# Order of the last softmax-maxima split and the attention-output normalisation on the vector engine, around the shared PSUM bank at the end of the score loop

A Trainium2 kernel in raw Bass, reviewed for correctness before it was run.

## The reference

~~~python
import numpy as np
import jax
import jax.numpy as jnp
def _softmax(x, axis=-1):
    return jax.nn.softmax(x, axis=axis)
def _gelu(x):
    return jax.nn.gelu(x, approximate=True)
def _silu(x):
    return jax.nn.silu(x)
def _sigmoid(x):
    return jax.nn.sigmoid(x)
def _layernorm(x, axis=-1, eps=1e-05):
    m = jnp.mean(x, axis=axis, keepdims=True)
    v = jnp.var(x, axis=axis, keepdims=True)
    return (x - m) / jnp.sqrt(v + eps)
def _scatter_add(tgt, idx, src, axis=0):
    return tgt.at[idx].add(src)
def _segment_sum(src, seg, n):
    return jax.ops.segment_sum(src, seg, n)
kernel_name = 'mk_seq_postln_d1_jaxref_r8_59decb'
def setup_inputs(seed: int=0):
    np.random.seed(seed)
    _w = jnp.asarray
    def _L0_attn_setup():
        import jax, jax.numpy as jnp
        import numpy as np
        B, T, D = (2, 256, 512)
        H, KVH = (32, 8)
        HD = D // H
        key = jax.random.key(seed)
        ks = jax.random.split(key, 5)
        s = 0.02
        return {'x': jax.random.normal(ks[0], (B, T, D), dtype=jnp.float32), 'Wq': jax.random.normal(ks[1], (D, D), dtype=jnp.float32) * s, 'bq': jnp.zeros((D,), dtype=jnp.float32), 'Wk': jax.random.normal(ks[2], (D, KVH * HD), dtype=jnp.float32) * s, 'bk': jnp.zeros((KVH * HD,), dtype=jnp.float32), 'Wv': jax.random.normal(ks[3], (D, KVH * HD), dtype=jnp.float32) * s, 'bv': jnp.zeros((KVH * HD,), dtype=jnp.float32), 'Wo': jax.random.normal(ks[4], (D, D), dtype=jnp.float32) * s, 'bo': jnp.zeros((D,), dtype=jnp.float32)}
    _L0_attn_in = _L0_attn_setup()
    def _L0_ffn_setup():
        import jax, jax.numpy as jnp
        import numpy as np
        HIDDEN = 512
        INTER = 1376
        def _ternary_quantize(w):
            scale = jnp.mean(jnp.abs(w))
            return jnp.clip(jnp.round(w / scale), -1.0, 1.0) * scale
        key = jax.random.key(seed)
        kx, kg, ku, kd = jax.random.split(key, 4)
        x = jax.random.normal(kx, (2, 256, HIDDEN), dtype=jnp.float32)
        w_gate = _ternary_quantize(jax.random.normal(kg, (INTER, HIDDEN), dtype=jnp.float32) * 0.02)
        w_up = _ternary_quantize(jax.random.normal(ku, (INTER, HIDDEN), dtype=jnp.float32) * 0.02)
        w_down = _ternary_quantize(jax.random.normal(kd, (HIDDEN, INTER), dtype=jnp.float32) * 0.02)
        return {'x': x, 'w_gate': w_gate, 'w_up': w_up, 'w_down': w_down}
    _L0_ffn_in = _L0_ffn_setup()
    _d = {'L0_attn_x': _L0_attn_in['x'], 'L0_attn_Wq': _L0_attn_in['Wq'], 'L0_attn_bq': _L0_attn_in['bq'], 'L0_attn_Wk': _L0_attn_in['Wk'], 'L0_attn_bk': _L0_attn_in['bk'], 'L0_attn_Wv': _L0_attn_in['Wv'], 'L0_attn_bv': _L0_attn_in['bv'], 'L0_attn_Wo': _L0_attn_in['Wo'], 'L0_attn_bo': _L0_attn_in['bo'], 'L0_ffn_w_gate': _L0_ffn_in['w_gate'], 'L0_ffn_w_up': _L0_ffn_in['w_up'], 'L0_ffn_w_down': _L0_ffn_in['w_down']}
    _x0 = _d['L0_attn_x']
    _d['L0_attn_x'] = jax.random.normal(jax.random.fold_in(jax.random.key(seed), 1), (4, 256, 512), dtype=_x0.dtype)
    del _x0
    return _d
def reference(L0_attn_x, L0_attn_Wq, L0_attn_bq, L0_attn_Wk, L0_attn_bk, L0_attn_Wv, L0_attn_bv, L0_attn_Wo, L0_attn_bo, L0_ffn_w_gate, L0_ffn_w_up, L0_ffn_w_down):
    def _L0_attn_ref(x, Wq, bq, Wk, bk, Wv, bv, Wo, bo):
        import jax, jax.numpy as jnp
        import numpy as np
        B, T, D = (2, 256, 512)
        H, KVH = (32, 8)
        HD = D // H
        b, t, d = x.shape
        h, kvh = (H, KVH)
        hd = d // h
        q = (x @ Wq + bq).reshape(b, t, h, hd).transpose(0, 2, 1, 3)
        k = (x @ Wk + bk).reshape(b, t, kvh, hd).transpose(0, 2, 1, 3)
        v = (x @ Wv + bv).reshape(b, t, kvh, hd).transpose(0, 2, 1, 3)
        rep = h // kvh
        k = jnp.repeat(k, rep, axis=1)
        v = jnp.repeat(v, rep, axis=1)
        scale = 1.0 / np.sqrt(hd).astype(np.float32)
        scores = jnp.einsum('bhqd,bhkd->bhqk', q, k) * scale
        mask = jnp.triu(jnp.full((t, t), -jnp.inf, dtype=scores.dtype), k=1)
        scores = scores + mask
        attn = jax.nn.softmax(scores, axis=-1)
        out = jnp.einsum('bhqk,bhkd->bhqd', attn, v)
        out = out.transpose(0, 2, 1, 3).reshape(b, t, d)
        out = out @ Wo + bo
        return out
    def _L0_ffn_ref(x, w_gate, w_up, w_down):
        import jax, jax.numpy as jnp
        import numpy as np
        HIDDEN = 512
        INTER = 1376
        def _ternary_quantize(w):
            scale = jnp.mean(jnp.abs(w))
            return jnp.clip(jnp.round(w / scale), -1.0, 1.0) * scale
        xf = x.astype(jnp.float32) / 128.0
        gate = jnp.einsum('bsh,ih->bsi', xf, w_gate)
        up = jnp.einsum('bsh,ih->bsi', xf, w_up)
        inter = jax.nn.silu(gate) * up
        inter_q = jnp.trunc(jnp.clip(inter * 128.0, -128.0, 127.0)).astype(jnp.int8)
        down = jnp.einsum('bsi,hi->bsh', inter_q.astype(jnp.float32), w_down)
        out = jnp.trunc(jnp.clip(down * 128.0, -128.0, 127.0)).astype(jnp.int8)
        return out
    x = L0_attn_x
    x = _layernorm(x + _L0_attn_ref(x, L0_attn_Wq, L0_attn_bq, L0_attn_Wk, L0_attn_bk, L0_attn_Wv, L0_attn_bv, L0_attn_Wo, L0_attn_bo), axis=-1)
    x = _layernorm(x + _L0_ffn_ref(x, L0_ffn_w_gate, L0_ffn_w_up, L0_ffn_w_down), axis=-1)
    return x
_drawn_inputs = setup_inputs
def setup_inputs(seed=0):
    import zlib
    import numpy as np
    out = dict(_drawn_inputs(seed))
    spreads = {'L0_attn_bq': (0.0, 0.8),
     'L0_attn_bk': (0.0, 0.8),
     'L0_attn_bv': (0.0, 0.1),
     'L0_attn_bo': (0.0, 0.1)}
    factors = {'L0_attn_Wq': 8.0, 'L0_attn_Wk': 8.0}
    for name, (base, spread) in spreads.items():
        noise = np.random.default_rng([zlib.crc32(name.encode()), seed]).standard_normal(out[name].shape)
        drawn = base * np.exp(spread * noise) if base else spread * noise
        out[name] = jnp.asarray(drawn.astype(out[name].dtype))
    for name, factor in factors.items():
        out[name] = (out[name] * factor).astype(out[name].dtype)
    return out
~~~

## The kernel before

This version deadlocked:

~~~text
DeadlockException: Deadlock detected!
simulate(): machine quiescent with 12 timeline(s) still parked — deadlock:
  core 0 I-115: parked on SemWait { wait: SyncWait { sync_type: semaphore, id: 142, ant_name: Some("max_lo"), wait_mode: sem_ge_imm, wait_value: Some(8), wait_reg: None }, receive_overhead_ns: 0 }
  core 0 I-1802: parked on DeviceAcquire { device: Engine { engine: PE, component: WAIT_STAGE }, role: OTHER, parts: DeviceParts { mask: 65535, mode: 0 } }
  core 0 I-1802: parked on SemWait { wait: SyncWait { sync_type: semaphore, id: 149, ant_name: Some("o_norm"), wait_mode: sem_ge_imm, wait_value: Some(25), wait_reg: None }, receive_overhead_ns: 29 }
  core 0 I-1803: parked on DeviceAcquire { device: Engine { engine: PE, component: WAIT_STAGE }, role: OTHER, parts: DeviceParts { mask: 65535, mode: 0 } }
  core 0 I-1807: parked on DeviceAcquire { device: Engine { engine: PE, component: WAIT_STAGE }, role: OTHER, parts: DeviceParts { mask: 65535, mode: 0 } }
  core 0 I-277: parked on SemWait { wait: SyncWait { sync_type: semaphore, id: 166, ant_name: Some("wd_hi"), wait_mode: sem_ge_imm, wait_value: Some(1), wait_reg: None }, receive_overhead_ns: 35 }
  core 0 I-279: parked on DeviceAcquire { device: Engine { engine: Pool, component: WAIT_STAGE }, role: OTHER, parts: DeviceParts { mask: 65535, mode: 0 } }
  core 0 I-281: parked on DeviceAcquire { device: Engine { engine: Pool, component: WAIT_STAGE }, role: OTHER, parts: DeviceParts { mask: 65535, mode: 0 } }
[cut]
~~~

Parts that the change does not touch are left out, as marked.

~~~python
from contextlib import ExitStack
import concourse.bass as bass
from concourse import mybir
ALU = mybir.AluOpType
ACT = mybir.ActivationFunctionType
AX = mybir.AxisListType
F32 = mybir.dt.float32
F32R = mybir.dt.float32r
BF16 = mybir.dt.bfloat16
I16 = mybir.dt.int16
I32 = mybir.dt.int32
P = 128
WARM_UP = 10
BANK = 512
LN_EPS = 1e-5
MASKED = -1e30
ROUND_TO_INT = 1.5 * 2.0 ** 23
TRUNC_OFFSET = 0.5 - 2.0 ** -13
ABS_12_BITS = 0x7FFFF000
def layer(nc, xT, x_tok, w_qkv, b_qkv, w_o, b_o, w_gate_up, w_down, out):
    D, N = xT.shape
    T = 256
    HD = 16
    H = D // HD
    KV = (w_qkv.shape[1] - D) // 2 // HD
    REP = H // KV
    NB = N // T
    TT = N // P
    C = D // P
    I_TILES = w_down.shape[0]
    HALF = N // 2
    TTH = TT // 2
    STEPS = NB * KV
    UNIT = 4
    UH = UNIT * REP
    KVD = KV * HD
    QKV = D + 2 * KVD
    W4 = 4 * HD
    EXTRA = 3 * HD
    LAG2, LAGV, LAGT = 6, 7, 8
    SCALE = float(HD) ** -0.5
    assert REP == 4 and C == 4 and T == 2 * P and QKV == 768
    ctx = ExitStack()
    with ctx:
        def keep(name, shape, dt):
            return ctx.enter_context(nc.sbuf_tensor(name, shape, dt))
        def sem(name):
            return ctx.enter_context(nc.semaphore(name))
        bank = [ctx.enter_context(nc.psum_tensor(f"bank{i}", [P, BANK], F32)) for i in range(8)]
# ... lines 50 to 59 left out
        def in_turn(stack):
            return lambda name, shape, dt: stack.enter_context(nc.sbuf_tensor(name, shape, dt))
        with ExitStack() as first:
            sb = in_turn(first)
            o_tok = sb("o_tok", [P, TT, D], F32)
            with ExitStack() as attention:
# ... lines 66 to 74 left out
                QT = sb("QT", [P, H // 2, HALF], F32R)
                KT = sb("KT", [P, 2, KV, HALF], F32R)
# ... lines 77 to 136 left out
        TR = H // 2 // 4 + 1
# ... lines 138 to 149 left out
        WO_AT = range(26, 26 + C)
        GU_AT = range(30, 32)
        project_behind = {STEPS + 1 + k: k for k in range(TT - 2)}
        def at(s):
            return s // KV, s % KV, s // KV % (NB // 2)
# ... lines 155 to 160 left out
        PAIRED = (I_TILES - 1) // 2
# ... lines 162 to 172 left out
        def _(sp):
# ... lines 174 to 181 left out
            def maxima(u):
                b, g0 = u * UNIT // KV, u * UNIT % KV
                cols = slice(b % 2 * T, b % 2 * T + T)
                sp.wait_ge(max_lo, u + 1)
                sp.wait_ge(max_hi, u + 1)
                for j in range(2):
                    for r in range(2):
                        row = W4 * j + EXTRA + r
                        sp.dma_start(QT[row:row + 1, 2 * g0:2 * g0 + UH // 2, cols].bitcast(F32),
                                     max_rows[j:UH:2, u % 2, r, :].bitcast(F32)).then_inc(max_in, 16)
            for u in range(STEPS // UNIT - 2):
                maxima(u)
            sp.wait_ge(stack_t, TR * TT)
# ... lines 195 to 200 left out
            weights(1, 1)
            for u in range(STEPS // UNIT - 2, STEPS // UNIT):
                maxima(u)
            with sp.Fori(1, PAIRED) as i:
# ... lines 205 to 283 left out
        def _(pe):
# ... lines 285 to 356 left out
            def transpose_maxima(u):
                pe.wait_ge(max1, UNIT * (u + 1))
                pe.wait_ge(max0, UNIT * (u + 1))
                if o_transposed[0]:
                    pe.wait_ge(o_norm, o_transposed[0])
# ... lines 362 to 366 left out
            def scores_t(s):
                b, g, bh = at(s)
                pe.wait_ge(max_in, 64 * (s // UNIT + 1))
                q = QT[:, 2 * g:2 * g + 2, bh * T:bh * T + T]
                for a in range(2):
# ... lines 372 to 406 left out
            def transpose_ot(tt):
# ... lines 408 to 411 left out
                else:
                    pe.wait_ge(max0, STEPS)
                    pe.wait_ge(max1, STEPS)
                    pe.wait_ge(wo_hi, C)
                    pe.wait_ge(wo_lo, C)
# ... lines 417 to 432 left out
            def transpose_x1(tt):
                pe.wait_ge(x1_done, tt + 1)
                if tt == 0:
                    pe.wait_ge(exp_done, 3 * STEPS)
                    pe.wait_ge(o_out, STEPS)
                if tt >= 4:
                    pe.wait_ge(x1_lo, tt - 3)
# ... lines 440 to 460 left out
            transpose_stacks(2)
            for i in range(STEPS + LAGT):
                if i < STEPS:
                    scores0(i)
                    scores1(i)
                if i and i % UNIT == 0 and i < STEPS:
                    transpose_maxima(i // UNIT - 1)
                    max_transposed[0] = i // UNIT
                if project_behind.get(i):
                    transpose_ot(project_behind[i])
                if LAG2 <= i < STEPS + LAG2:
                    scores_t(i - LAG2)
                if LAGV <= i < STEPS + LAGV:
                    pv(i - LAGV)
                if i == STEPS + LAGT - 1:
                    transpose_x1(0)
                if i >= LAGT:
                    transpose_o(i - LAGT)
                if i == STEPS:
                    transpose_maxima(i // UNIT - 1)
                    max_transposed[0] = i // UNIT
                    transpose_ot(0)
                if i in qkv_behind:
# ... lines 484 to 545 left out
            DOWN = (4, 5, 6, 7)
# ... lines 547 to 549 left out
            for tt in range(TT):
# ... lines 551 to 554 left out
                for t in range(I_TILES):
                    if tt % TTH == 0 and t >= I_TILES - 2:
                        pe.wait_ge(inter_done, 2 * t + 1 + tt // TTH)
                    mm(o, inter_q[:, t, tok], wdh[:, t, :], t == 0, False)
# ... lines 559 to 561 left out
        def _(act):
# ... lines 563 to 592 left out
            def probabilities(e):
                p = probs[:, e % 2]
                for a in range(3):
                    act.wait_ge(st_done, 3 * e + a + 1)
                    if a == 0 and e >= 2:
                        act.wait_ge(pv_done, e - 1)
                    if a < 2:
# ... lines 600 to 602 left out
                        dst = p[:, 1].rearrange("p (c a) q -> p a c q", a=2)
                        src = bank[5][:, :].rearrange("p (a c q) -> p a c q", a=2, c=2)
                    nc.scalar.activation(dst, src, ACT.Exp, scale=SCALE).then_inc(exp_done, 1)
            def copy_o(e):
                act.wait_ge(pv_done, e + 1)
                if e >= 2:
                    act.wait_ge(o_t, e - 1)
                nc.scalar.copy(o_cols[:, e % 2, :], bank[6][:, 0:T]).then_inc(o_out, 1)
            def split_gate_up(slot, free=None):
                if free is not None:
                    act.wait_ge(up_done, free)
                nc.scalar.copy(guh[:, slot], gu_raw[:, slot]).then_inc(gu_hi, 1)
            def deviation(first, last, var, done):
                act.wait_ge(var, last)
                nc.scalar.activation(std[:, first:last], mean_var[:, first:last, 1], ACT.Sqrt,
                                     bias=eps_col[:, 0:1]).then_inc(done, 1)
            stack_hi(0)
            stack_hi(1)
            copy_stacks(0)
            stack_hi(2)
            copy_stacks(1)
            act.wait_ge(x2_in, 16)
            act.wait_ge(kv_done, TTH)
            for c in range(C):
                split_x(c, 1)
            stack_hi(3)
            copy_stacks(2)
            for i in range(STEPS + LAGT):
                if i in project_behind:
                    o_hi(project_behind[i])
                if LAG2 <= i < STEPS + LAG2:
                    probabilities(i - LAG2)
                if i == STEPS + LAGV - 1:
                    deviation(0, TTH, var_done, std_done)
                if LAGV <= i < STEPS + LAGV:
                    copy_o(i - LAGV)
                if i in qkv_behind:
                    stack_hi(qkv_behind[i])
                if i in stacks_behind:
                    copy_stacks(stacks_behind[i])
                if i in WO_AT:
                    if i == WO_AT[0]:
                        act.wait_ge(wo_in, 16)
                    nc.scalar.copy(woh[:, i - WO_AT[0], :], wo_raw[:, i - WO_AT[0], :]).then_inc(wo_hi, 1)
                if i in GU_AT:
                    act.wait_ge(raw_in[i - GU_AT[0]], 32)
                    split_gate_up(i - GU_AT[0])
            def x1_high(tt):
                act.wait_ge(x1_t, tt + 1)
                nc.scalar.copy(x1h[:, :, tt * P:(tt + 1) * P],
                               bank[3 + tt % 4][:, :].rearrange("p (c q) -> p c q", c=C)).then_inc(x1_hi, 1)
            act.wait_ge(o_out, STEPS)
            for tt in range(TT - 2, TT):
                o_hi(tt)
            for tt in range(TTH):
                x1_high(tt)
            deviation(TTH, TT, var_done, std_done)
            for tt in range(TTH, TT):
                x1_high(tt)
            def split_down(t, slot):
                nc.scalar.copy(wdh[:, t, :], wd_raw[:, slot, :]).then_inc(wd_hi, 1)
            def silu_sign(k, unit):
                act.wait_ge(gate_done, unit + 1)
                if not (isinstance(unit, int) and unit < 2):
                    act.wait_ge(inter_done, unit - 1)
                nc.scalar.activation(silu_g[:, k % 2, :], bank[2 * k][:, :], ACT.Silu, scale=1.0 / 128).then_inc(silu_done, 1)
                act.wait_ge(val_done, unit + 1)
                nc.scalar.activation(sign[:, k % 2, :], val[:, k % 2, :], ACT.Sign).then_inc(sign_done, 1)
            act.wait_ge(wo_done, TT)
            for t in range(2):
                split_down(t, t)
            for k in range(4):
                silu_sign(k, k)
                if k % 2:
                    act.wait_ge(raw_in[k // 2], 64)
                    split_gate_up(k // 2, k + 1)
                    split_down(k // 2 + 2, k // 2)
            with act.Fori(1, PAIRED - 1) as i:
                for k in range(4):
                    silu_sign(k, 4 * i + k)
                    if k % 2:
                        act.wait_ge(raw_in[k // 2], 32 * i + 64)
                        split_gate_up(k // 2, 4 * i + (k + 1))
                        split_down(2 * i + (k // 2 + 2), k // 2)
            for k in range(4):
                silu_sign(k, 4 * (PAIRED - 1) + k)
                if k == 1:
                    act.wait_ge(raw_in[0], 32 * (PAIRED + 1))
                    split_gate_up(0, 4 * (PAIRED - 1) + 2)
                    split_down(I_TILES - 1, 0)
            for k in range(2):
                silu_sign(k, 4 * PAIRED + k)
            for tt in range(TT):
                act.wait_ge(dmag_done, tt + 1)
                if tt >= 2:
                    act.wait_ge(var2_done, tt - 1)
                nc.scalar.activation(sign[:, tt % 2, :], bank[4 + tt % 4][:, :], ACT.Sign).then_inc(dsign_done, 1)
                deviation(tt, tt + 1, var2_done, std2_done)
        @block.vector
        def _(dve):
            steps = [0]
            def then(ins, base=0):
                ins.then_inc(dve_step, 1)
                steps[0] += 1
                dve.wait_ge(dve_step, base + steps[0])
            def split_x(c, half):
                dve.wait_ge(x_hi, C * half + c + 1)
                nc.vector.tensor_tensor(xl[:, c, :], x_raw[:, c, :], xh[:, c, :].bitcast(F32), ALU.subtract).then_inc(x_lo, 1)
            for c in range(C):
                dve.wait_ge(w_hi, c + 1)
                nc.vector.tensor_tensor(wl[:, c, :], w_raw[:, c, :], wh[:, c, :].bitcast(F32), ALU.subtract).then_inc(w_lo, 1)
                split_x(c, 0)
            dve.wait_ge(bias_in, 32)
            def bias_qkv(tt):
                par = tt % 2
                if tt >= 2:
                    dve.wait_ge(q_lo, tt - 1)
                    dve.wait_ge(k_lo, tt - 1)
                dve.wait_ge(q_done, tt + 1)
                nc.vector.tensor_tensor(qkv_rows[:, par, 0:D], bank[qkv_banks(tt)[0]][:, :], bqkv_rows[:, 0:D],
                                        ALU.add).then_inc(q_biased, 1)
                dve.wait_ge(kv_done, tt + 1)
                nc.vector.tensor_tensor(qkv_rows[:, par, D:QKV], bank[qkv_banks(tt)[1]][:, 0:2 * KVD], bqkv_rows[:, D:QKV],
                                        ALU.add).then_inc(kv_biased, 1)
                dve.wait_ge(kv_biased, tt + 1)
                nc.vector.tensor_copy(v_ones[:, tt, :, 0:HD],
                                      qkv_rows[:, par, D + KVD:QKV].rearrange("p (h d) -> p h d", d=HD)).then_inc(v_in, 1)
            def copy_stacks(tt):
                if tt == 0:
                    dve.wait_ge(consts, 11)
                for j in copied_by(tt)[1]:
                    dve.wait_ge(stack_t, TR * tt + j + 1)
                    out_of_bank(nc.vector.tensor_copy, tt, j, t_dve, 1)
            def maxima0(s):
                u, v = s // UNIT % 2, s % UNIT
                if s // UNIT >= 2 and v == 0:
                    dve.wait_ge(max_t, s // UNIT - 1)
                dve.wait_ge(s0_done, s + 1)
                nc.vector.tensor_reduce(neg_max[:, u, 0, REP * v:REP * (v + 1)],
                                        bank[0][:, :].rearrange("p (h k) -> p h k", h=REP),
                                        AX.X, ALU.max, negate=True).then_inc(max0, 1)
            def maxima1(s):
                u, v = s // UNIT % 2, s % UNIT
                dve.wait_ge(s1_done, s + 1)
                for a in range(2):
                    ins = nc.vector.tensor_reduce(neg_max[:, u, 1, REP * v + 2 * a:REP * v + 2 * a + 2],
                                                  bank[1 + a][:, :].rearrange("p (h k) -> p h k", h=2),
                                                  AX.X, ALU.max, negate=True)
                ins.then_inc(max1, 1)
            def split_maxima(m):
                dve.wait_ge(max_t, m + 1)
                if m >= 2:
                    dve.wait_ge(max_in, 64 * (m - 1))
                nc.vector.tensor_copy(max_rows[:, m % 2, 0, :], bank[7][0:UH, 0:T]).then_inc(max_hi, 1)
                dve.wait_ge(max_hi, m + 1)
                nc.vector.tensor_tensor(max_rows[:, m % 2, 1, :], bank[7][0:UH, 0:T],
                                        max_rows[:, m % 2, 0, :].bitcast(F32), ALU.subtract).then_inc(max_lo, 1)
            def normalise_o(e):
                b, g, _ = at(e)
                o = bank[7][:, 0:2 * P].rearrange("p (t h r) -> p t h r", t=2, h=REP)
                dve.wait_ge(o_t, e + 1)
                nc.vector.reciprocal(inv_sum[:, :, :], o[:, :, :, HD]).then_inc(sum_inv, 1)
                dve.wait_ge(sum_inv, e + 1)
                nc.vector.tensor_tensor(
                    o_tok[:, 2 * b:2 * b + 2, g * REP * HD:(g + 1) * REP * HD].rearrange("p t (h d) -> p t h d", d=HD),
                    o[:, :, :, 0:HD], inv_sum[:, :, :].unsqueeze(3).to_broadcast([P, 2, REP, HD]),
                    ALU.mult).then_inc(o_norm, 1)
            def o_lo(tt):
                dve.wait_ge(ot_hi, tt + 1)
                nc.vector.tensor_tensor(ol[:, tt % 2].rearrange("p c q -> p (c q)"), bank[ot_bank(tt)][:, :],
                                        oh[:, tt % 2].rearrange("p c q -> p (c q)").bitcast(F32),
                                        ALU.subtract).then_inc(ot_lo, 1)
            def add_residual(tt):
                dve.wait_ge(wo_done, tt + 1)
                dve.wait_ge(x_bo, tt + 1)
                nc.vector.tensor_tensor(x1[:, tt, :], bank[1 + tt % 2][:, :], x1[:, tt, :], ALU.add).then_inc(y_done, 1)
            def attention_moments(tt):
                dve.wait_ge(y_done, tt + 1)
                moments(x1[:, tt, :], tt, var_done)
            def moments(y, n, done):
                then(nc.vector.bn_stats(stats[:, :], y))
                nc.vector.bn_aggr(mean_var[:, n, :], stats[:, :]).then_inc(done, 1)
            def normalise(dst, y, n, done):
                nc.vector.tensor_scalar(dst, y, mean_var[:, n, 0:1], rstd[:, n:n + 1],
                                        ALU.subtract, ALU.mult).then_inc(done, 1)
            def low_x1(n):
                tok = slice(n * P, (n + 1) * P)
                dve.wait_ge(x1_hi, n + 1)
                nc.vector.tensor_tensor(x1l[:, :, tok], bank[3 + n % 4][:, :].rearrange("p (c q) -> p c q", c=C),
                                        x1h[:, :, tok].bitcast(F32), ALU.subtract).then_inc(x1_lo, 1)
            bias_qkv(0)
            bias_qkv(1)
            copy_stacks(0)
            bias_qkv(2)
            copy_stacks(1)
            bias_qkv(3)
            copy_stacks(2)
            for i in range(STEPS + LAGT):
                if i < STEPS:
                    maxima0(i)
                if i and i % UNIT == 0 and i <= STEPS:
                    split_maxima(i // UNIT - 1)
                if i in project_behind:
                    o_lo(project_behind[i])
                if i < STEPS:
                    maxima1(i)
                if i == STEPS + LAGT - 2:
                    dve.wait_ge(std_done, 1)
                    then(nc.vector.reciprocal(rstd[:, 0:TTH], std[:, 0:TTH]))
                    normalise(x1[:, 0, :], x1[:, 0, :], 0, x1_done)
                if i >= LAGT:
                    normalise_o(i - LAGT)
                if i == STEPS + LAGT - 2:
                    normalise(x1[:, 1, :], x1[:, 1, :], 1, x1_done)
                if i in qkv_behind:
                    bias_qkv(qkv_behind[i])
                if i in stacks_behind:
                    copy_stacks(stacks_behind[i])
                if i - 1 in project_behind and project_behind[i - 1] < TT - 3:
                    add_residual(project_behind[i - 1])
                    attention_moments(project_behind[i - 1])
            for tt in range(2, TTH):
                normalise(x1[:, tt, :], x1[:, tt, :], tt, x1_done)
            o_lo(TT - 2)
            o_lo(TT - 1)
            add_residual(TT - 3)
            for tt in range(TTH):
                low_x1(tt)
            attention_moments(TT - 3)
            for tt in range(TT - 2, TT):
                add_residual(tt)
                attention_moments(tt)
            dve.wait_ge(std_done, 2)
            then(nc.vector.reciprocal(rstd[:, TTH:TT], std[:, TTH:TT]))
            for tt in range(TTH, TT):
                normalise(x1[:, tt, :], x1[:, tt, :], tt, x1_done)
            for tt in range(TTH, TT):
                low_x1(tt)
            def magnitude(k, src):
                return nc.vector.tensor_scalar(mag[:, k, :].bitcast(I32), src.bitcast(I32), ABS_12_BITS, None,
                                               ALU.bitwise_and)
            def floor_magnitude(k, base=0):
                then(nc.vector.tensor_scalar(floor_mag[:, k, :], mag[:, k, :], TRUNC_OFFSET, 128.0, ALU.subtract, ALU.min), base)
            def quantise(k, t, unit, base=0):
                dve.wait_ge(up_done, unit + 1)
                dve.wait_ge(silu_done, unit + 1)
                nc.vector.tensor_tensor(val[:, k % 2, :], silu_g[:, k % 2, :], bank[2 * k + 1][:, :], ALU.mult).then_inc(val_done, 1)
                dve.wait_ge(val_done, unit + 1)
                then(magnitude(k % 2, val[:, k % 2, :]), base)
                floor_magnitude(k % 2, base)
                dve.wait_ge(sign_done, unit + 1)
                then(nc.vector.tensor_tensor(q_int[:, k % 2, :], floor_mag[:, k % 2, :], sign[:, k % 2, :], ALU.mult), base)
                nc.vector.tensor_scalar(inter_q[:, t, k % 2 * HALF:(k % 2 + 1) * HALF], q_int[:, k % 2, :], 127.0, 128.0,
                                        ALU.min, ALU.mult).then_inc(inter_done, 1)
            for k in range(4):
                quantise(k, k // 2, k)
            before = steps[0]
            PER_PAIR = 4 * 3
            with dve.Fori(1, PAIRED - 1) as i:
                for k in range(4):
                    quantise(k, 2 * i + k // 2, 4 * i + k, PER_PAIR * i - PER_PAIR)
            assert steps[0] == before + PER_PAIR
            steps[0] = before + PER_PAIR * (PAIRED - 2)
            for k in range(4):
                quantise(k, 2 * (PAIRED - 1) + k // 2, 4 * (PAIRED - 1) + k)
            for k in range(2):
                quantise(k, I_TILES - 1, 4 * PAIRED + k)
            for tt in range(TT):
                k = tt % 2
                dve.wait_ge(down_done, tt + 1)
                magnitude(k, bank[4 + tt % 4][:, :]).then_inc(dmag_done, 1)
                dve.wait_ge(dmag_done, tt + 1)
                floor_magnitude(k)
                dve.wait_ge(dsign_done, tt + 1)
                then(nc.vector.tensor_tensor(q_int[:, k, :], floor_mag[:, k, :], sign[:, k, :], ALU.mult))
                if tt >= 2:
                    dve.wait_ge(stored[k], 16 * (tt // 2))
                then(nc.vector.scalar_tensor_tensor(out=y[:, k, :], in0=q_int[:, k, :], scalar=127.0, in1=x1[:, tt, :],
                                                    op0=ALU.min, op1=ALU.add))
                moments(y[:, k, :], tt, var2_done)
                dve.wait_ge(std2_done, tt + 1)
                then(nc.vector.reciprocal(rstd[:, tt:tt + 1], std[:, tt:tt + 1]))
                normalise(y[:, k, :], y[:, k, :], tt, out_done)
def kernel(L0_attn_x, L0_attn_Wq, L0_attn_bq, L0_attn_Wk, L0_attn_bk, L0_attn_Wv, L0_attn_bv, L0_attn_Wo, L0_attn_bo,
           L0_ffn_w_gate, L0_ffn_w_up, L0_ffn_w_down):
    import numpy as np
    import concourse.bacc as bacc
    from concourse.bass_utils import run_bass_kernel_spmd
    x = np.asarray(L0_attn_x)
    batches, tokens, width = x.shape
    x_tok = x.reshape(batches * tokens, width)
    gate, up, down = (np.asarray(w) for w in (L0_ffn_w_gate, L0_ffn_w_up, L0_ffn_w_down))
    inner = gate.shape[0]
    tiles = -(-inner // P)
    chunks = width // P
    def inner_tiles(w):
        padded = np.zeros((tiles * P, width), w.dtype)
        padded[:inner] = w
        return padded.reshape(tiles, P, chunks, P).transpose(0, 3, 2, 1)
    down_t = np.zeros((tiles * P, width), down.dtype)
    down_t[:inner] = down.T
    arrays = {
        "xT": x_tok.T,
        "x_tok": x_tok,
        "w_qkv": np.concatenate([np.asarray(w) for w in (L0_attn_Wq, L0_attn_Wk, L0_attn_Wv)], axis=1),
        "b_qkv": np.concatenate([np.asarray(b) for b in (L0_attn_bq, L0_attn_bk, L0_attn_bv)]),
        "w_o": np.asarray(L0_attn_Wo),
        "b_o": np.asarray(L0_attn_bo),
        "w_gate_up": np.stack([inner_tiles(gate), inner_tiles(up)], axis=2),
        "w_down": down_t.reshape(tiles, P, width),
    }
    arrays = {name: np.ascontiguousarray(a) for name, a in arrays.items()}
    nc = bacc.Bacc("TRN2", target_bir_lowering=False, num_devices=1)
    args = [nc.dram_tensor(name, a.shape, mybir.dt.from_np(a.dtype), kind="ExternalInput").ap() for name, a in arrays.items()]
    args.append(nc.dram_tensor("out", x_tok.shape, mybir.dt.from_np(x_tok.dtype), kind="ExternalOutput").ap())
    layer(nc, *args)
    got = run_bass_kernel_spmd(nc, [arrays], core_ids=[0]).results[0]["out"]
    return got.reshape(x.shape)
~~~

## The change

The kernel runs one post-LN attention and ternary-FFN layer as a hand-synchronised software pipeline, in which bank 7 alternates between transposed attention outputs and transposed row maxima. At step `STEPS` the PE transposes output 24 before it transposes the maxima of the last unit. The change gives the vector engine the same order for that one step: it normalises output 24 first and then splits the last unit's maxima into high and low parts. All earlier units keep the split near the top of the step.

~~~diff
--- before.py
+++ after.py
@@ -799,9 +799,9 @@
             copy_stacks(2)
             for i in range(STEPS + LAGT):
                 if i < STEPS:
                     maxima0(i)
-                if i and i % UNIT == 0 and i <= STEPS:
+                if i and i % UNIT == 0 and i < STEPS:
                     split_maxima(i // UNIT - 1)
                 if i in project_behind:
                     o_lo(project_behind[i])
                 if i < STEPS:
@@ -811,8 +811,10 @@
                     then(nc.vector.reciprocal(rstd[:, 0:TTH], std[:, 0:TTH]))
                     normalise(x1[:, 0, :], x1[:, 0, :], 0, x1_done)
                 if i >= LAGT:
                     normalise_o(i - LAGT)
+                if i == STEPS:
+                    split_maxima(i // UNIT - 1)
                 if i == STEPS + LAGT - 2:
                     normalise(x1[:, 1, :], x1[:, 1, :], 1, x1_done)
                 if i in qkv_behind:
                     bias_qkv(qkv_behind[i])
~~~

## The check

The check is the build for the chip, then a run in the instruction-level simulator with its race detector on. The run must end, and the outputs must be finite and agree with the reference within bounds. The ways it can end:

A. it passes
B. a data race: two accesses to the same memory (SBUF, PSUM or DRAM) that nothing orders, a PSUM bank conflict among them
C. a semaphore race: a wait that different increments can meet, or an increment or clear that is not ordered with a wait and can change what the wait sees
D. deadlock or hang: instructions wait on each other for ever, whether the build finds the cycle, the simulator stops, or the run times out
E. NaN or inf turns up in an output or on the way
F. wrong values: finite, but they differ from the reference by more than the check allows
G. a read of memory that was never written or still holds another tile's data, or an access out of bounds
H. the build refuses the kernel: no space, an operand or instruction that the hardware rules do not allow, or a check of the builder such as low-precision accumulation
I. the chip stops the program with an error

## The review, before the run

Constants: STEPS = 32, UNIT = 4, LAG2/LAGV/LAGT = 6/7/8, TT = 8, eight units of maxima.

**The old cycle.** At i = 32 the PE runs `transpose_o(24)`, then `transpose_maxima(7)`, which waits for `o_norm` ≥ 25 (the value in the dump). The DVE ran `split_maxima(7)` first, waiting for `max_t` ≥ 8, with `normalise_o(24)` behind it. Each waited for the other.

**The new order at i = 32.** On the DVE, `maxima0`, `o_lo` (keys start at 33) and `maxima1` are all absent. `normalise_o(24)` needs `o_t` ≥ 25, which the PE gives before its maxima transpose. `o_norm` then reaches 25, the PE transposes, `max_t` reaches 8, and `split_maxima(7)` runs. The split is issued once per unit: `i < STEPS` covers units 0 to 6, `i == STEPS` covers unit 7.

**Earlier units.** At i = 4(u+1) < 32 the PE transposes maxima before `transpose_o(i-8)`. Its `o_norm` wait is i-8, met by the DVE in step i-1. The DVE still splits before normalising, so the two agree.

**Bank 7.** The PE overwrites output 24 only after `pe.wait_ge(o_norm, o_transposed[0])`. The split reads after `max_t`. `transpose_o(25)` must wait for `max_lo` ≥ 8. Its body is cut, but `max_transposed[0] = i // UNIT` is set right after the transpose, and units 1 to 6 depend on the same mechanism.

**`max_rows` and `max_in`.** `split_maxima(7)` waits for 384, and unit 6 also increments `max_in`. The PE passed `scores_t(26)`, which waits for 448, before it raised `max_t` to 8. So both units have landed and no mix of increments can meet the wait early. `maxima(7)` on SP needs `max_lo` and `max_hi` ≥ 8, both from i = 32. `scores_t(28)` at i = 34 needs 512, so that chain closes.

**Steps 33 to 39, which the old run never completed.**
- `transpose_ot(0)` is issued at PE step 32. ACT `o_hi(0)` and DVE `o_lo(0)` follow at 33.
- `transpose_ot(1..5)` open PE steps 34 to 38, and the matching `o_hi` and `o_lo` come in the same steps. Each `o_lo(tt)` precedes the next transpose.
- ACT `copy_o(26)` at 33 needs `pv_done` ≥ 27 (PE 33) and `o_t` ≥ 25 (PE 32). PE `transpose_o(25)` needs ACT's copy from step 32.
- `attention_moments(3)` ends DVE step 37, so ACT's `deviation(0, TTH, ...)` at 38 finds `var_done` ≥ 4 and the DVE's `std_done` wait at 38 is met.
- `transpose_x1(0)` at PE 39 needs `x1_done` ≥ 1 (DVE 38), `exp_done` ≥ 96 (ACT 37) and `o_out` ≥ 32 (ACT 38). None depends on a later PE instruction.

**After the loop.** DVE `o_lo(6)` and `o_lo(7)` need ACT's `o_hi`, then PE transposes that need `o_norm` = 32 from DVE step 39. `add_residual(5)`, `low_x1(0..3)` and the second half follow without a backward edge in the visible code. `x1_high(0)` sits behind `o_hi(6)`, so a reuse of attention memory by `x1h` should come after `transpose_o(31)`.

**Other engines.** In the dump SP waits for `max_lo` ≥ 8 and Pool for `wd_hi` ≥ 1. SP had therefore already issued `weights(1, 1)`, and Pool had reached the down-weight split.

**DVE hazards.** `inv_sum` is guarded by `sum_inv`, and the split's second instruction by `max_hi`. The `dve_step` count is untouched, because neither moved function uses `then`.

**Shapes and numerics.** Operands, dtypes and arithmetic are the same; only issue order moved.

**Least trust:** the hidden PE tail and `ot_bank`, because the earlier stop at step 32 kept the simulator from exercising the x1 overlap and the last projections. A second cycle or a bank race could sit there, but the visible partners leave no sign of one.

A 0.82, B 0.05, C 0.02, D 0.06, E 0.01, F 0.02, G 0.01, H 0.005, I 0.005

Forecast: A.

## The result

The version passed the check.

## Why

The two versions differ only in where the vector engine issues `split_maxima(7)`, and the first deadlocked while the second passed. That pair decides that the order at step `STEPS` = 32 was the cause.

**The old cycle, in code order.**
- PE, step 32: `transpose_o(24)` comes first. `transpose_maxima(7)` follows and waits at `pe.wait_ge(o_norm, o_transposed[0])`. The dump shows a PE instruction parked on `o_norm` ≥ 25.
- DVE, step 32, before the change: `split_maxima(7)` comes first and waits at `dve.wait_ge(max_t, m + 1)`, which is 8. `normalise_o(24)`, which brings `o_norm` to 25, stands behind it.

PE therefore waited for a DVE instruction that was queued behind a wait for PE's own next transpose. SP's park on `max_lo` ≥ 8 is a consequence. No DVE line is among the dump lines printed, so the DVE half is read from the code.

**The new order.** From other engines `normalise_o(24)` needs only `o_t` ≥ 25, which `transpose_o(24)` supplies before PE reaches its maxima transpose. Then `o_norm` = 25, `max_t` = 8, and the split runs.

**Units 0 to 6.** The split stays early, under `i < STEPS`. At i = 28, PE transposes unit 6 needing `o_norm` ≥ 20, given by `normalise_o(19)` in DVE step 27. `transpose_o(20)` comes after that on PE, so split before normalise is the matching order there.

**Bank 7.** PE does not overwrite output 24 until `o_norm` says it was read, and the split reads only after `max_t`. What holds `transpose_o(25)` back until the split has read the bank is left out. `max_transposed[0] = i // UNIT` points to a wait on the split, and the race detector was on in the passing run.

**`max_rows`.** Unit 7 reuses the slot of unit 5, so the split waits for `max_in` ≥ 64 × 6 = 384. Unit 6 increments the same semaphore. PE's `scores_t(26)` in step 32 waits for 448 before `max_t` can reach 8, so all of units 0 to 6 have landed.

**Slips that would have broken it (not run).**
- Leaving `i <= STEPS` at the first place keeps the old cycle.
- Omitting the new `if i == STEPS:` call leaves `max_lo` at 7. SP stops in `maxima(7)`, and PE cannot get past `scores_t(28)`, which needs `max_in` ≥ 512, if a left-out wait on the split does not stop it earlier.
- Moving every unit's split behind `normalise_o` would put the wait for `o_t` ≥ 21 at step 28 ahead of the split of unit 6. If `transpose_o(20)` waits for that split, as the bookkeeping suggests, this is a new deadlock.
- Dropping PE's `o_norm` wait in the old version would end this cycle, but PE would then write maxima over part of output 24 before DVE reads it, because the split and its wait for `max_t` ≥ 8 stand ahead of `normalise_o(24)`.

**Not settled.** The pass shows that steps 33 to 39 and the tail complete in the simulator with outputs within the check's bounds. It does not show which left-out line guards each reuse there, nor what the reordering costs or gains in time.

## On a chip

No run on a chip is shown. The Trainium skill's PSUM page says that two engines on one bank and quadrant at once raise `PSUM_COLLISION`, reads included. Around step 32 bank 7 therefore relies on its semaphore waits: `o_t`, `o_norm` and `max_t` in the printed code, and a wait for the split's last read of the bank. That read raises `max_lo`; `max_hi` comes before it and would be too early. PE's wait for it is not in the printed lines.

## The review in hindsight

The review was right. The deciding step was listing both engines' instructions at i = 32 in code order and seeing that the one thing `normalise_o(24)` needs from another engine is `o_t` ≥ 25, "which the PE gives before its maxima transpose". It then checked that the earlier units needed the opposite order and got it.

The `max_in` argument was also worked out properly: the wait for 384 alone could count unit 6's increments, and the review found PE's wait for 448 that closes the gap.

One statement is firmer than its support: "`transpose_o(25)` must wait for `max_lo` ≥ 8" rests on a body that is left out. The review said so in its next sentence, and it placed its least trust in the left-out PE tail, so the gap was marked.

## What to carry to other kernels

When two engines take turns in one PSUM bank, write out each engine's order of writes and reads for every kind of step, and check that the reader consumes in the order the writer produces. Look separately at the first and last trips: here units 1 to 6 needed the split before the normalise (the step of unit 0 has no normalise), and unit 7 needed the reverse. After moving a call to another place in a loop, count that it still runs once per unit, and recheck waits on semaphores that later units also increment.
